# A change to a kernel

A Trainium2 kernel in raw Bass. Each change is traced through the code before it is run; then its result is given, and at the end why.

## The inputs

The reference program's inputs, by name, type and shape:

~~~text
x: float32 [12500, 128]
src: int32 [412500]
dst: int32 [412500]
edge_attr_64: float32 [412500, 64]
L0_gnn_W_in: float32 [128, 128]
L0_gnn_b_in: float32 [128]
L0_gnn_W_out: float32 [128, 128]
L0_gnn_b_out: float32 [128]
L0_gnn_w_ih: float32 [384, 256]
L0_gnn_w_hh: float32 [384, 128]
L0_gnn_b_ih: float32 [384]
L0_gnn_b_hh: float32 [384]
L1_gnn_W1: float32 [320, 128]
L1_gnn_b1: float32 [128]
L1_gnn_W2: float32 [128, 128]
L1_gnn_b2: float32 [128]
L1_gnn_Wa: float32 [64, 1]
L1_gnn_ba: float32 [1]
~~~

## The kernel

This version passes the check below. Parts that the changes do not touch are left out, as marked.

~~~python
import concourse.bass as bass
from concourse import mybir
import numpy as np
F32 = mybir.dt.float32
I32 = mybir.dt.int32
BF16 = mybir.dt.bfloat16
ALU = mybir.AluOpType
ACT = mybir.ActivationFunctionType
AXX = mybir.AxisListType.X
P = 128
N, D, E, BOND = 12500, 128, 412500, 64
NB = -(-N // P)
# ... lines 13 to 15 left out
BK = HU * HV
TP = 125
TT = E // TP
assert TP * TT == E and BK >= NB
RING = 16
# ... lines 21 to 24 left out
assert SLOTS >= (E + NB * (P - 1)) // P
SG = 27
SCOLS = P * SG
assert SCOLS >= SLOTS + RING
HS = SLOTS // 2
SIDE = HS * P
A_TURNS, B_TURNS = 112, 110
S_TURNS = A_TURNS + B_TURNS
assert A_TURNS * RING >= (SIDE + NB * (P - 1)) // P
assert B_TURNS * RING >= (E - SIDE + 2 * NB * (P - 1)) // P
SG_S = A_TURNS * RING // P
S_COLS = 2 * P * SG_S
assert S_COLS >= S_TURNS * RING + RING
QW = 4
QUADROWS = QW * P
QPS = 5
QSTEPS = HS // HALF
QSIDE = QSTEPS // 2 * QPS
assert QSIDE >= (SIDE + NB * (QUADROWS - 1)) // QUADROWS
assert QSIDE >= (E - SIDE + NB * (P - 1) + NB * (QUADROWS - 1)) // QUADROWS
SG_Q = 5
Q_COLS = QSIDE + P * SG_Q
assert P * SG_Q >= QSIDE + QPS
MIX = 16
assert MIX >= HALF + QPS and (QSTEPS + 1) * MIX <= S_COLS
HC, CG = 110, 5
HSTEPS = TT // HC
assert HSTEPS * HC == TT and HSTEPS % 2 == 0 and HC % CG == 0 and CG * HU <= P
PT = 10
PIECES = 3 * D
XW = PIECES // 2
IDS = BOND
XS = IDS + 2
REC = XS + D + 1
WIN = REC - BOND
SRC_NONE, DST_NONE = NB * P, 16000
# ... lines 61 to 66 stand in the diff
CROWS = 110
RINGW = 8800
class Chain:
    def __init__(self, engine, sem):
        self.engine, self.sem, self.base, self.turn, self.per, self.n = engine, sem, 0, 0, 0, 0
    def loop(self, turn, per):
        self.turn, self.per, self.n = turn, per, 0
    def end(self, turns):
        assert self.n == self.per, (self.n, self.per)
        self.base += turns * self.per
        self.turn, self.per, self.n = 0, 0, 0
    def mark(self, instruction):
        instruction.then_inc(self.sem, 1)
        self.n += 1
        if self.per == 0:
            self.base += 1
            self.n = 0
            return self.base
        return self.n
    def wait(self, mark=None):
        if self.per == 0:
            self.engine.wait_ge(self.sem, self.base if mark is None else mark)
        else:
            mark = self.n if mark is None else mark
            self.engine.wait_ge(self.sem, self.turn * self.per + (self.base + mark))
    def link(self, instruction):
        self.mark(instruction)
        self.wait()
class Core:
    def __init__(self, nc, ins, out):
        self.nc, self.ins, self.out = nc, ins, out
        def sb(name, shape, dt=F32):
            return nc.alloc_sbuf_tensor(name, shape, dt)
        self.consts = sb("consts", [P, 3 * P + SG + SG_S + SG_Q])
        self.iota = self.consts[:, 0:P]
        self.ident = self.consts[:, P:2 * P]
# ... lines 103 to 106 left out
        self.before = sb("before", [P, P], BF16)
        self.after = sb("after", [P, P], BF16)
        self.ident_b = sb("ident_b", [P, P], BF16)
        self.ones = sb("ones", [P, P], BF16)
        self.ones_f = sb("ones_f", [P, P])
# ... lines 112 to 115 left out
        self.p3_b = self.p3_flat.bitcast(BF16).rearrange("p (b d) -> p b d", d=PIECES)
        self.acc = sb("acc", [P, NB + 1, D + 1])
        self.acc_flat = self.acc[:, :, :].rearrange("p a b -> p (a b)")
        self.ring = sb("ring", [P, RINGW])
# ... lines 120 to 129 left out
        self.sum_out = self.p3_flat[:, 0:(NB + 1) * (D + 1)].rearrange("p (b d) -> p b d", d=D + 1)
        self.spare = self.p3_flat[:, (NB + 1) * (D + 1):(NB + 1) * XW]
        self.bank = [nc.alloc_psum_tensor(f"bank{n}", [P, 512], F32) for n in range(8)]
        self.iota_p = self.bank[7][:, 0:P]
        def dram(name, shape, dt=F32):
            return nc.dram_tensor(name, shape, dt).ap()
# ... lines 136 to 138 left out
        self.x_pad = dram("x_padded", [NPAD, D])
# ... lines 140 to 151 left out
    def part(self, first, words):
        return self.ring[:, first:first + words]
    def sem(self, name):
        self.stage_sems.append(self.nc.alloc_semaphore(name))
        return self.stage_sems[-1]
    def sems(self, name, n):
        return [self.sem(f"{name}{k}") for k in range(n)]
    def weight(self, n, width=D, part=P):
        return self.w[0:part, n * D:n * D + width]
W_IN, W_OUT, W_IH1, W_IH2, W_HH, W_1A, W_1B, W_2, W_1C, W_A = 0, 1, 2, 5, 8, 11, 12, 13, 14, 15
B_IH, B_HH, B_1 = 0, 3, 6
def load_constants_and_count(c):
    nc, ins = c.nc, c.ins
# ... lines 165 to 167 left out
    s_flag, s_cs, s_step, s_viol = c.sem("flag_sum"), c.sem("counts_copied"), c.sem("count_steps"), c.sem("violations")
# ... lines 169 to 173 left out
    after = scratch[:, 7000:7000 + TT // 2].bitcast(BF16)
# ... lines 175 to 189 left out
    with nc.Block() as block:
        @block.sync
        def _(sp):
            sp.dma_start(raw[:, 0, 0:TT], ins["src"].rearrange("(p t) -> p t", p=TP)).then_inc(s_ids, 16)
            sp.dma_start(raw[:, 1, 0:TT], ins["dst"].rearrange("(p t) -> p t", p=TP)).then_inc(s_ids, 16)
            sp.wait_ge(s_fill, 1)
            with nc.allow_non_contiguous_dma(reason="one id per partition"):
                sp.dma_start(raw[0:TP - 1, 1, TT:TT + 1],
                             ins["dst"].rearrange("(p t) -> p t", p=TP)[1:TP, 0:1]).then_inc(s_edge, 16)
            sp.wait_ge(s_pads, 1)
            sp.dma_start(c.ids_d[E:E + P, :], pad_ids).then_inc(s_out, 16)
            for edges in c.edges:
                sp.dma_start(edges[SIDE:SIDE + QUADROWS, :].rearrange("(p k) r -> p k r", k=QW),
                             blank.unsqueeze(1).to_broadcast([P, QW, REC])).then_inc(s_out, 16)
            sp.dma_start(c.bond_d[E:E + P, :], blank_x[:, 0:BOND]).then_inc(s_out, 16)
            sp.dma_start(c.x_pad[N:NPAD, :], blank_x[0:NPAD - N, :]).then_inc(s_out, 16)
# ... lines 206 to 296 left out
def make_slot_tables(c, jobs, label):
    nc = c.nc
    s_in, s_step, s_made, s_out = (c.sem(label + "_counts_in"), c.sem(label + "_steps"), c.sem(label + "_made"),
# ... lines 300 to 304 left out
    upto, zero, rest = c.part(0, BK), c.part(128, BK), c.part(256, BK)
    with nc.Block() as block:
# ... lines 307 to 321 left out
        def _(dve):
            step = Chain(dve, s_step)
            step.link(nc.vector.memset(zero, 0.0))
            for k, (row, slotno, tables, col, limit, shift_by) in enumerate(jobs):
# ... lines 326 to 329 left out
                nodes = c.part(512, sg).bitcast(BF16)[:, 0:sg]
# ... lines 331 to 357 left out
def sort_by_dst(c):
    nc = c.nc
    s_step, s_h, s_rank, s_pos = c.sem("sort_steps"), c.sem("sort_hot"), c.sem("sort_ranks"), c.sem("sort_positions")
    s_run, s_go, s_bond = c.sem("sort_run_in"), c.sem("sort_go"), c.sem("sort_bonds_in")
# ... lines 362 to 439 left out
    s_in, s_hi, s_rem, s_mid, s_low, s_zero = (c.sem("x_in"), c.sem("x_high"), c.sem("x_rest"), c.sem("x_mid"),
                                               c.sem("x_low"), c.sem("x_zero"))
# ... lines 442 to 485 left out
def sum_in_first(c):
    nc = c.nc
    s_tab, s_ready, s_zero, s_step, s_go = (c.sem("p_tables"), c.sem("p_iota"), c.sem("p_zeroed"), c.sem("p_steps"),
                                            c.sem("p_go"))
# ... lines 490 to 493 left out
    PAIRS, BANKS, W = RING // 2, 4, D + 1
    gath = c.part(0, RING * W).rearrange("p (k r) -> p k r", k=RING)
    top = RING * W
# ... lines 497 to 630 left out
def sort_records(c):
    nc = c.nc
    s_tab, s_run, s_first, s_step = c.sem("r_tables"), c.sem("r_run_in"), c.sem("r_first"), c.sem("r_steps")
    s_ids, s_bond, s_sc = c.sems("r_ids_in", RING), c.sems("r_bonds_in", RING), c.sems("r_scattered", RING)
    s_idf, s_hot, s_t, s_tc = c.sem("r_ids_read"), c.sem("r_hot"), c.sem("r_turned"), c.sem("r_turned_copied")
    s_rank, s_read, s_x, s_xv, s_pos, s_go = (c.sem("r_ranks"), c.sem("r_ranks_read"), c.sem("r_x_done"),
                                              c.sem("r_x_copied"), c.sem("r_positions"), c.sem("r_go"))
    QUADS, BK1 = RING // QUAD, NB + 1
    rec = c.part(0, RING * REC).rearrange("p (k r) -> p k r", k=RING)
    top = RING * REC
# ... lines 641 to 659 left out
    turned = [c.bank[1 + n][:, 0:QUAD * P // 2].bitcast(BF16).rearrange("p (k b) -> p k b", k=QUAD) for n in range(2)]
    found = [c.bank[3 + n][:, :].rearrange("p (k d) -> p k d", k=QUAD) for n in range(2)]
    with nc.Block() as block:
# ... lines 663 to 696 left out
        def _(dve):
# ... lines 698 to 719 left out
            def place(i, q):
                g, ks = q // 2, slice(QUAD * q, QUAD * (q + 1))
                dve.wait_ge(s_rank, i * QUADS + (q + 1))
                for j in range(QUAD):
                    nc.vector.tensor_tensor_reduce(
                        junk[:, j, :], ranks[:, j, :], hist[g][:, QUAD * q % HALF + j, :], 1.0, 0.0, ALU.mult, ALU.add,
                        posf[:, q, j:j + 1]).then_inc(s_read, 1)
                for k in range(QUAD * q, QUAD * (q + 1)):
                    dve.wait_ge(s_sc[k], 16 * i)
                dve.wait_ge(s_read, i * RING + QUAD * (q + 1))
                nc.vector.tensor_copy(pos[:, ks], posf[:, q, :]).then_inc(s_pos, 1)
# ... lines 731 to 739 left out
        def _(pe):
# ... lines 741 to 743 left out
            def count(weights, j, q):
                hot_src = hist[q // 2][:, QUAD * q % HALF + j, :]
                return nc.tensor.matmul(ranks[:, j, :], weights[:, :], hot_src, start=False, stop=False,
                                        skip_group_check=True)
# ... lines 748 to 823 left out
def sum_rest(c):
    nc = c.nc
    s_zero, s_step, s_go = c.sem("s_zeroed"), c.sem("s_steps"), c.sem("s_go")
# ... lines 827 to 830 left out
    PAIRS, IN_BANKS, W = RING // 2, 2, D + 1
    GROUPS = ((0, 3), (3, QPS))
    gath = c.part(0, RING * W).rearrange("p (k r) -> p k r", k=RING)
    top = RING * W
# ... lines 835 to 845 left out
    with nc.Block() as block:
        @block.sync
        def _(sp):
            def load_ids(u, g):
                starts = slot_values(c, mybir.EngineType.SP, D_STARTS, u * HALF + HS, HALF)
                sp.wait_ge(s_idx, u + 1)
                for k, start in zip(range(g * HALF, (g + 1) * HALF), starts):
                    sp.dma_start(ids[:, k, :], c.ids_d[bass.ds(start, P), :]).then_inc(s_ids[g], 16)
# ... lines 854 to 872 left out
        def _(dve):
            step = Chain(dve, s_step)
            nc.vector.memset(gath[:, :, D:W], 1.0).then_inc(s_zero, 1)
            nc.vector.memset(c.sum_out, 0.0).then_inc(s_zero, 1)
            dve.wait_ge(s_zero, 2)
            def prepare_in(i, g, ahead=0):
                a, b = g * HALF, (g + 1) * HALF
                dve.wait_ge(s_ids[g], i * (16 * HALF) + 16 * HALF * (ahead + 1))
# ... lines 881 to 883 left out
                step.wait()
                nc.vector.tensor_tensor(hot_in[:, a:b, :], lo_in.unsqueeze(2).to_broadcast([P, HALF, P]),
                                        c.iota_p.unsqueeze(1).to_broadcast([P, HALF, P]), ALU.is_equal).then_inc(s_hot_in, 1)
            def prepare_out(i, g, h, ahead=0):
                a, b = GROUPS[h]
                lo = lo_out[:, a * QW:b * QW]
                dve.wait_ge(s_win[2 * g + h], i * (16 * (b - a)) + 16 * (b - a) * (ahead + 1))
# ... lines 891 to 897 left out
            def add_in(u, r, blocks):
                dve.wait_ge(s_agg_in, u * (PAIRS // 2) + (PAIRS + r + 1))
                for k in range(2 * r, 2 * r + 2):
                    to = c.acc[:, bass.ds(blocks[k], 1), :].rearrange("p o d -> p (o d)")
                    dve.wait_ge(s_acc_in, u * HALF + (k + 2 * IN_BANKS))
                    nc.vector.tensor_tensor(to, in_bank[r % IN_BANKS][:, k % 2 * W:(k % 2 + 1) * W], to,
                                            ALU.add).then_inc(s_acc_in, 1)
            def add_out(u, j, blocks):
                dve.wait_ge(s_agg_out, u * QPS + (2 * QPS + j + 1))
                to = c.sum_out[:, bass.ds(blocks[HALF + j], 1), :].rearrange("p o d -> p (o d)")
                dve.wait_ge(s_acc_out, u * QPS + (j + QPS))
                nc.vector.tensor_tensor(to, out_bank[j], to, ALU.add).then_inc(s_acc_out, 1)
# ... lines 910 to 933 left out
        def _(pool):
            pool.wait_ge(s_zero, 2)
            with pool.Fori(0, HS // RING) as i:
                for g in range(2):
                    pool.wait_ge(s_idx, i * 2 + (g + 3))
                    pool.wait_ge(s_agg_in, i * PAIRS + PAIRS // 2 * (g + 1))
                    pool.sem_inc(s_go, 1)
                    for k in range(g * HALF, (g + 1) * HALF):
                        pool.indirect_dma_start(
                            out=gath[:, k, 0:D], out_offset=None, in_=c.ins["x"],
# ... lines 944 to 946 left out
        def _(pe):
            pe.sem_inc(s_idx, 2)
            pe.sem_inc(s_agg_in, PAIRS)
            pe.sem_inc(s_agg_out, 2 * QPS)
            pe.sem_inc(s_acc_in, 2 * IN_BANKS)
            pe.sem_inc(s_acc_out, QPS)
            pe.wait_ge(s_zero, 2)
            def sum_out(u, g, j):
                for h, (a, b) in enumerate(GROUPS):
                    if j == a:
                        pe.wait_ge(s_hot_out, u * 2 + (h + 1))
                pe.wait_ge(s_acc_out, u * QPS + (j + 1))
                for k in range(QW):
                    last = nc.tensor.matmul(out_bank[j], hot_out[:, j * QW + k, :], win[:, g * QPS + j, k, 2:2 + W],
                                            start=(k == 0), stop=(k == QW - 1))
                last.then_inc(s_agg_out, 1)
            def sum_in(i, g, r):
                u = 2 * i + g
                if r == 0:
                    pe.wait_ge(s_hot_in, u + 1)
                pe.wait_ge(s_acc_in, u * HALF + (2 * r + 2))
                for k in range(2 * r, 2 * r + 2):
                    pe.wait_ge(s_g[g * HALF + k], 16 * i + 16)
                    last = nc.tensor.matmul(in_bank[r % IN_BANKS][:, k % 2 * W:(k % 2 + 1) * W], hot_in[:, g * HALF + k, :],
                                            gath[:, g * HALF + k, :], start=True, stop=True)
                last.then_inc(s_agg_in, 1)
            with pe.Fori(0, QSTEPS // 2) as i:
                for g in range(2):
                    u = 2 * i + g
                    sum_out(u, g, 0)
                    sum_in(i, g, 0)
                    sum_out(u, g, 1)
                    sum_out(u, g, 2)
                    sum_in(i, g, 1)
                    sum_out(u, g, 3)
                    sum_in(i, g, 2)
                    sum_out(u, g, 4)
                    sum_in(i, g, 3)
# ... lines 985 to 1037 stand in the diff
            step = Chain(dve, s_step)
# ... lines 1039 to 1130 stand in the diff
            nc.tensor.matmul(c.bank[2][:, 0:3 * D], col_in, c.weight(W_IH1, 3 * D), start=True, stop=False,
                             skip_group_check=True)
            nc.tensor.matmul(c.bank[2][:, 0:3 * D], col_out, c.weight(W_IH2, 3 * D), start=False, stop=False,
                             skip_group_check=True)
            nc.tensor.matmul(c.bank[2][:, 0:2 * D], third, row(B_HH, 2 * D), start=False, stop=False,
                             skip_group_check=True)
# ... lines 1137 to 1218 stand in the diff
                for n in range(2):
                    b = 2 * i + n
# ... lines 1221 to 1227 stand in the diff
                pool.wait_ge(s_hout[n], 8 * NB)
                pool.wait_ge(s_qout[n], 8 * NB)
def messages(c):
    nc = c.nc
    s_zero, s_step, s_go = c.sem("m_zeroed"), c.sem("m_steps"), c.sem("m_go")
    s_ld, s_g = c.sems("m_loaded", RING), c.sems("m_gathered", RING)
    s_idx, s_hot, s_t, s_tc, s_x = c.sem("m_index"), c.sem("m_onehot"), c.sem("m_transposed"), c.sem("m_t_copied"), c.sem("m_pre_done")
    s_pre, s_w, s_msg, s_agg, s_acc = c.sem("m_pre_added"), c.sem("m_weights"), c.sem("m_msg"), c.sem("m_sum_done"), c.sem("m_added")
    EW = BOND + 2
    top = RING * EW
    edge = c.part(0, top).rearrange("p (k r) -> p k r", k=RING)
    gath = c.part(top, RING * (D + 1)).rearrange("p (k d) -> p k d", d=D + 1)
    top += RING * (D + 1)
    msg = c.part(top, RING * (D + 1)).rearrange("p (k d) -> p k d", d=D + 1)
    top += RING * (D + 1)
    onehot = c.part(top, RING * P).rearrange("p (k d) -> p k d", d=P)
    top += RING * P
    hot_t = [c.part(top + n * (QUAD * P // 2), QUAD * P // 2).bitcast(BF16) for n in range(2)]
    top += QUAD * P
    bond_t = [c.part(top + n * QUAD * P, QUAD * P)[0:BOND, :] for n in range(2)]
    assert top + 2 * QUAD * P <= RINGW
    lo = [c.small[:, 16 + 8 * g:24 + 8 * g] for g in range(2)]
    gidx = [c.small[:, 64 + 8 * g:72 + 8 * g].bitcast(I32) for g in range(2)]
    t_bank, b_bank, x_bank, sums = c.bank[0:2], c.bank[2:4], c.bank[4:6], c.bank[6:8]
    PAIRS, QUADS = RING // 2, RING // QUAD
    with nc.Block() as block:
        @block.sync
        def _(sp):
            for edges, first, last in ((c.edges[0], 0, A_TURNS), (c.edges[1], A_TURNS, S_TURNS + 1)):
                with sp.Fori(first, last) as i:
                    for g in range(2):
                        starts = slot_values(c, mybir.EngineType.SP, S_STARTS, i * RING + g * HALF, HALF)
                        for k, start in zip(range(g * HALF, (g + 1) * HALF), starts):
                            if k % QUAD == 0:
                                sp.wait_ge(s_t, i * QUADS + (k // QUAD + 1))
                            sp.dma_start(edge[:, k, :], edges[bass.ds(start, P), 0:EW]).then_inc(s_ld[k], 16)
        def find(dve, step, i, g):
# ... lines 1265 to 1268 left out
            step.link(nc.vector.tensor_tensor(lo[g], edge[:, a:b, IDS], c.blk_s[:, bass.ds(i * RING + a, HALF)],
                                              ALU.subtract))
# ... lines 1271 to 1275 left out
        def _(dve):
            step = Chain(dve, s_step)
            nc.vector.memset(c.acc[:, :, :], 0.0).then_inc(s_zero, 1)
            nc.vector.memset(gath[:, :, D:D + 1], 0.0).then_inc(s_zero, 1)
            nc.vector.memset(c.p3[:, NB, :], 0.0).then_inc(s_zero, 1)
            dve.wait_ge(s_zero, 3)
# ... lines 1282 to 1285 left out
            def add_gathered(i, q):
# ... lines 1287 to 1289 left out
                for h in range(2):
                    rows = gath[:, QUAD * q + 2 * h:QUAD * q + 2 * h + 2, :]
                    x = x_bank[h][:, 0:2 * (D + 1)].rearrange("p (k d) -> p k d", k=2)
                    nc.vector.tensor_tensor(rows[:, :, 0:D], x[:, :, 0:D], rows[:, :, 0:D], ALU.add).then_inc(s_pre, 1)
                    nc.vector.tensor_copy(rows[:, :, D], x[:, :, D]).then_inc(s_pre, 1)
            add_gathered(0, 0)
            with dve.Fori(0, S_TURNS) as i:
                step.loop(i, 2)
                def add_sums(q):
                    for r in range(2 * q, 2 * q + 2):
                        dve.wait_ge(s_agg, i * PAIRS + (r + 1))
                        for j in range(2):
                            k = 2 * r + j
                            dst = c.acc[:, bass.ds(blocks[k % HALF], 1), :].rearrange("p o d -> p (o d)")
                            nc.vector.tensor_tensor(dst, sums[r % 2][:, j * (D + 1):(j + 1) * (D + 1)], dst,
                                                    ALU.add).then_inc(s_acc, 1)
# ... lines 1306 to 1324 left out
        def _(pool):
            pool.wait_ge(s_zero, 3)
            def gather(i, q):
# ... lines 1328 to 1331 left out
                pool.sem_inc(s_go, 1)
# ... lines 1333 to 1342 left out
        def _(pe):
            pe.sem_inc(s_t, QUADS)
            pe.sem_inc(s_msg, RING)
            pe.sem_inc(s_acc, 4)
            pe.sem_inc(s_pre, 4)
            pe.wait_ge(s_zero, 3)
            def transposes(i, q, first=False):
                pe.wait_ge(s_hot, i * RING + QUAD * (q + 1))
                if not first:
                    pe.wait_ge(s_tc, i * (2 * QUADS) + 2 * (q - 1))
                for j in range(QUAD):
                    pe.wait_ge(s_ld[QUAD * q + j], 16 * i + 16)
                for j in range(QUAD):
                    nc.tensor.transpose(t_bank[q % 2][:, j * P:(j + 1) * P], onehot[:, QUAD * q + j, :], c.ident)
                for j in range(QUAD):
                    last = nc.tensor.transpose(b_bank[q % 2][0:BOND, j * P:(j + 1) * P],
                                               edge[:, QUAD * q + j, 0:BOND], c.ident)
                last.then_inc(s_t, 1)
            def products(i, q):
                blocks = slot_values(c, mybir.EngineType.PE, S_BLOCKS, i * RING + QUAD * q, QUAD)
                pe.wait_ge(s_tc, i * (2 * QUADS) + 2 * (q + 1))
                for j in range(QUAD):
                    if j % 2 == 0:
                        pe.wait_ge(s_pre, i * (4 * QUADS) + (4 * q + j + 2))
                    out = x_bank[j // 2][:, (j % 2) * (D + 1):(j % 2 + 1) * (D + 1)]
                    bond, hot = bond_t[q % 2][:, j * P:(j + 1) * P], hot_t[q % 2][:, j * P:(j + 1) * P]
                    nc.tensor.matmul(out, bond, c.weight(W_1C, D + 1, BOND), start=True, stop=False,
                                     skip_group_check=True)
                    p = c.p3_b[:, bass.ds(blocks[j], 1), :].rearrange("p o d -> p (o d)")
                    nc.tensor.matmul(out[:, 0:D], hot, p[:, 0:D], start=False, stop=False, skip_group_check=True)
                    nc.tensor.matmul(out[:, 0:D], hot, p[:, D:2 * D], start=False, stop=False,
                                     skip_group_check=True)
                    last = nc.tensor.matmul(out[:, 0:D], hot,
p[:, 2 * D:3 * D],
                                            start=False, stop=True, skip_group_check=True)
                last.then_inc(s_x, 1)
# ... lines 1379 to 1397 left out
        def _(act):
# ... lines 1399 to 1406 left out
            with act.Fori(0, S_TURNS) as i:
                def message(q):
# ... lines 1409 to 1411 left out
                    nc.scalar.activation(weights, gath[:, QUAD * q:QUAD * (q + 1), D], ACT.Sigmoid,
                                         bias=c.ba[:, :]).then_inc(s_w, 1)
                    act.wait_ge(s_w, i * QUADS + (q + 1))
                    for j in range(QUAD):
                        k = QUAD * q + j
                        nc.scalar.activation(msg[:, k, 0:D], gath[:, k, 0:D], ACT.Relu,
                                             scale=msg[:, k, D:D + 1]).then_inc(s_msg, 1)
# ... lines 1419 to 1421 left out
def finish(c):
    nc = c.nc
    s_go = c.sem("go5")
    s_step, s_in, s_t, s_tc, s_y2, s_y, s_var, s_std = (c.sem("f_steps"), c.sems("f_in", 2), c.sem("f_t"), c.sem("f_tc"),
                                                       c.sem("f_prod"), c.sem("f_y"), c.sem("f_var"), c.sem("f_std"))
    s_sum = c.sem("f_sums")
    msg, o = c.part(2064, RING * (D + 1)).rearrange("p (k d) -> p k d", d=D + 1), c.part(4128, 2048)
    nodes = c.p3[:, :, 0:D]
    sums = [msg[:, 6 + n, 0:D] for n in range(2)]
# ... lines 1431 to 1433 left out
    t1 = msg[:, 5, 0:D]
    turned, product = c.bank[0:2], c.bank[2:4]
    mv = o[:, 0:2 * NB].rearrange("p (b k) -> p b k", k=2)
    rstd = o[:, 256:256 + NB]
    st, st2 = o[:, 400:406], o[:, 416:418]
# ... lines 1439 to 1455 left out
            def transpose(b, n):
                pe.wait_ge(s_sum, b + 1)
                pe.wait_ge(s_tc, b + 1)
                nc.tensor.transpose(turned[n][:, 0:P], sums[n], c.ident).then_inc(s_t, 1)
# ... lines 1460 to 1519 left out
def kernel(x, src, dst, edge_attr_64, L0_gnn_W_in, L0_gnn_b_in, L0_gnn_W_out, L0_gnn_b_out, L0_gnn_w_ih,
# ... lines 1521 to 1539 left out
    given, ins = {}, {}
    for name, array in arrays.items():
        given[f"in_{name}"] = np.ascontiguousarray(array)
        ins[name] = nc.dram_tensor(f"in_{name}", array.shape, mybir.dt.from_np(array.dtype), kind="ExternalInput").ap()
# ... lines 1544 to 1546 left out
~~~

## The check

Each version is built for the chip and then run in the instruction-level simulator with its race detector on. The run must end, and the outputs must be finite and agree with the reference within bounds. A version can fail by a data race, a semaphore race, a deadlock, NaN or inf, wrong values, a read of memory that it has not written, or a refusal by the build. The simulator fills memory that was never written with NaN and refuses most reads of bytes that still belong to an earlier tile.

## Change 1, to the kernel above

~~~diff
--- before.py
+++ after.py
@@ -61,6 +61,8 @@
 COPIES = 5
 SPARTS = 4
 assert TURNS % SPARTS == 0
+XSLOTS = 7
+assert NB % (2 * XSLOTS) == 0
 XPARTS = 7
 XB = NB // XPARTS
 assert XB * XPARTS == NB
@@ -985,53 +987,70 @@
 def node_update(c):
     nc, ins = c.nc, c.ins
     s_go, s_tab = c.sem("go3"), c.sem("n_tables")
-    s_in, s_step, s_m, s_t, s_tc = c.sems("n_in", 2), c.sem("n_steps"), c.sem("n_means"), c.sem("n_transposed"), c.sem("n_copied")
+    s_in, s_step, s_t, s_tc = c.sems("n_in", XSLOTS), c.sem("n_steps"), c.sem("n_transposed"), c.sem("n_copied")
     s_zero, s_col, s_fold, s_folded = c.sem("n_zeroed"), c.sem("n_bias_in"), c.sem("n_folds"), c.sem("n_folds_copied")
+    s_bias, s_biases, s_rc, s_mean = c.sem("n_bias_pieces"), c.sems("n_bias_rows", 3), c.sem("n_counts"), c.sem("n_means")
     s_gate, s_sig, s_pre, s_tanh = c.sem("n_gates"), c.sem("n_sig"), c.sem("n_pre"), c.sem("n_tanh")
     s_y, s_var, s_std, s_h, s_ht, s_htc = c.sem("n_y"), c.sem("n_var"), c.sem("n_std"), c.sem("n_h"), c.sem("n_ht"), c.sem("n_htc")
-    s_pq, s_pc, s_qc, s_hout, s_qout = c.sem("n_pq"), c.sem("n_p_copied"), c.sem("n_q_copied"), c.sems("n_h_out", 2), c.sems("n_q_out", 2)
-    s_split = c.sem("n_split")
-    g, m, o = c.part(0, 2064), c.part(2064, RING * (D + 1)), c.part(4128, 2048)
-    msg = m.rearrange("p (k d) -> p k d", d=D + 1)
+    s_pq, s_high, s_q, s_rem, s_mid, s_low = (c.sem("n_pq"), c.sem("n_p_high"), c.sem("n_q_copied"), c.sem("n_p_rest"),
+                                              c.sem("n_p_mid"), c.sem("n_p_low"))
+    s_hout, s_qout = c.sems("n_h_out", 2), c.sems("n_q_out", 2)
     W = D + 1
-    node_sum = c.sum_out
+    top = [0]
+    def place(words, part=P, dt=F32):
+        top[0] += words
+        return c.part(top[0] - words, words)[0:part, :].bitcast(dt)
+    xs = [place(D) for _ in range(XSLOTS)]
+    m_in, m_out = ([place(D) for _ in range(2)] for _ in range(2))
+    m_t = [place(3 * P) for _ in range(2)]
+    has_t = [place(P // 2, 9, BF16) for _ in range(2)]
+    rz = [place(2 * D) for _ in range(2)]
+    t1, t2, t3, keep, drop = (place(D) for _ in range(5))
+    col_in, col_out = place(D), place(D)
+    third = place(P, 1)
+    bias, rest = place(4 * D, 3), place(4 * D, 3)
+    rows9 = place(2 * D, 9, BF16)
+    piece = [place(2 * D, 3, BF16) for _ in range(2)]
+    b1_rest, b1_rows = place(D, 1), place(D // 2, 3, BF16)
+    b1_piece = [place(D // 2, 1, BF16) for _ in range(2)]
+    has = place((NB + 1) * 9 // 2 + 1, P, BF16)[:, 0:(NB + 1) * 9].rearrange("p (b c k) -> p b c k", c=3, k=3)
+    rc_in, rc_out = place(NB + 1), place(NB + 1)
+    mv = place(2 * (NB + 1)).rearrange("p (b k) -> p b k", k=2)
+    rstd = place(NB + 1)
+    st, st2 = place(6), place(2)
+    h1, hT, q, rem = ([place(D) for _ in range(2)] for _ in range(4))
+    assert top[0] <= RINGW
     nodes = c.acc[:, :, 0:D]
-    mx = [g[:, 2 * W + 256 * n:2 * W + 256 * (n + 1)] for n in range(2)]
-    m_out = [g[:, 2 * W + 512 + D * n:2 * W + 512 + D * (n + 1)] for n in range(2)]
-    m_t = [g[:, 2 * W + 768 + 4 * P * n:2 * W + 768 + 4 * P * (n + 1)] for n in range(2)]
-    xs = [m[:, D * n:D * (n + 1)] for n in range(2)]
-    rz = [m[:, 2 * D * (n + 1):2 * D * (n + 2)] for n in range(2)]
-    t1, t2, t3, col_in, col_out = (m[:, D * n:D * (n + 1)] for n in range(6, 11))
-    mv = o[:, 0:2 * (NB + 1)].rearrange("p (b k) -> p b k", k=2)
-    rstd = o[:, 256:256 + NB + 1]
-    st, st2 = o[:, 400:406], o[:, 416:418]
-    rcs = [o[:, 424 + 2 * n:426 + 2 * n] for n in range(2)]
-    h1 = [msg[:, n, 0:D] for n in range(2)]
-    hT = [msg[:, 2 + n, 0:D] for n in range(2)]
-    bias, third = o[:, 512:1024], o[0:1, 1024:1024 + P]
-    q = [msg[:, 4 + n, 0:D] for n in range(2)]
-    pf, rem = msg[:, 10, 0:D], msg[:, 11, 0:D]
-    gates, cand = c.bank[2:4], c.bank[4:6]
-    one = c.ones_f[0:1, 0:P]
+    turned, gates, cand = c.bank[0:2], c.bank[2:4], c.bank[4:6]
     row = lambda n, width=D: c.rows[0:1, n * D:n * D + width]
+    flat = lambda ap: ap.rearrange("p o d -> p (o d)")
+    TURN, TURNS_N = 2 * XSLOTS, NB // (2 * XSLOTS)
     with nc.Block() as block:
         @block.sync
         def _(sp):
+            sp.wait_ge(s_zero, 4)
+            with nc.allow_non_contiguous_dma(reason="one value per partition"):
+                sp.dma_start(col_in[:, 0:1], ins["b_in"]).then_inc(s_col, 16)
+                sp.dma_start(col_out[:, 1:2], ins["b_out"]).then_inc(s_col, 16)
+            for n in range(XSLOTS):
+                sp.dma_start(xs[n], c.x_pad[n * P:(n + 1) * P, :]).then_inc(s_in[n], 16)
             sp.dma_start(c.tab[S_STARTS:S_STARTS + 1, :], c.s_tables[0]).then_inc(s_tab, 16)
             sp.dma_start(c.tab[S_BLOCKS:S_BLOCKS + 1, :], c.s_tables[1]).then_inc(s_tab, 16)
             sp.dma_start(c.blk_s[:, :], c.s_tables[2].to_broadcast([P, S_COLS])).then_inc(s_tab, 16)
-            sp.wait_ge(s_zero, 6)
-            with nc.allow_non_contiguous_dma(reason="one value per partition"):
-                sp.dma_start(col_in[:, 0:1], ins["b_in"]).then_inc(s_col, 16)
-                sp.dma_start(col_out[:, 1:2], ins["b_out"]).then_inc(s_col, 16)
-            def load(b, n):
+            for k, at in ((1, 0), (2, 1), (3, 2)):
+                sp.wait_ge(s_bias, 2 * k)
+                source, b1_source = ((piece[0], b1_piece[0]), (piece[1], b1_piece[1]), (piece[0], b1_piece[0]))[at]
+                sp.dma_start(rows9[3 * at:3 * at + 3, :], source).then_inc(s_biases[at], 16)
+                sp.dma_start(b1_rows[at:at + 1, :], b1_source).then_inc(s_biases[at], 16)
+            def reload(i, j):
+                b = i * TURN + j
                 sp.wait_ge(s_y, b + 1)
-                sp.dma_start(xs[n], c.x_pad[bass.ds(b * P, P), :]).then_inc(s_in[n], 16)
-            with sp.Fori(0, NB // 2) as i:
-                for n in range(2):
-                    load(2 * i + n, n)
-            sp.wait_ge(s_y, NB + 1)
-            sp.dma_start(xs[0], c.x_pad[0:P, :]).then_inc(s_in[0], 16)
+                sp.dma_start(xs[j % XSLOTS], c.x_pad[bass.ds((b + XSLOTS) * P, P), :]).then_inc(s_in[j % XSLOTS], 16)
+            with sp.Fori(0, TURNS_N - 1) as i:
+                for j in range(TURN):
+                    reload(i, j)
+            for j in range(XSLOTS):
+                reload(TURNS_N - 1, j)
             sp.wait_ge(s_tab, 48)
         @block.vector
         def _(dve):
@@ -1039,92 +1058,91 @@
             nc.vector.memset(col_in, 0.0).then_inc(s_zero, 1)
             nc.vector.memset(col_out, 0.0).then_inc(s_zero, 1)
             nc.vector.memset(third, 0.0).then_inc(s_zero, 1)
-            for n in range(2):
-                nc.vector.memset(mx[n], 0.0).then_inc(s_zero, 1)
+            dve.wait_ge(s_zero, 3)
+            nc.vector.memset(third[:, 2:3], 1.0).then_inc(s_zero, 1)
+            nc.vector.memset(has, 1.0).then_inc(s_zero, 1)
+            step.mark(nc.vector.tensor_scalar(rc_in, c.acc[:, :, D], 1.0, None, ALU.max))
+            step.mark(nc.vector.tensor_scalar(rc_out, c.sum_out[:, :, D], 1.0, None, ALU.max))
             dve.wait_ge(s_zero, 5)
-            nc.vector.memset(third[:, 2:3], 1.0).then_inc(s_zero, 1)
-            for n in range(2):
-                nc.vector.memset(mx[n][:, D + 2:D + 3], 1.0).then_inc(s_zero, 1)
-            dve.wait_ge(s_zero, 8)
+            for k, sums in enumerate((c.acc, c.sum_out)):
+                nc.vector.tensor_scalar(has[:, :, :, k], sums[:, :, D:W].to_broadcast([P, NB + 1, 3]), 1.0, None,
+                                        ALU.min).then_inc(s_rc, 1)
+            step.wait()
+            nc.vector.reciprocal(rc_in, rc_in).then_inc(s_rc, 1)
+            nc.vector.reciprocal(rc_out, rc_out).then_inc(s_rc, 1)
             dve.wait_ge(s_fold, 1)
             nc.vector.tensor_copy(c.weight(W_IH1, 3 * D), c.bank[0][:, 0:3 * D]).then_inc(s_folded, 1)
             nc.vector.tensor_copy(c.weight(W_IH2, 3 * D), c.bank[1][:, 0:3 * D]).then_inc(s_folded, 1)
-            nc.vector.tensor_copy(bias[:, 0:3 * D], c.bank[2][:, 0:3 * D]).then_inc(s_folded, 1)
-            nc.vector.tensor_copy(bias[:, 3 * D:4 * D], c.bank[3][:, 0:D]).then_inc(s_folded, 1)
-            def means(b, n, turn):
-                into = c.acc[:, bass.ds(b, 1), :].rearrange("p o d -> p (o d)")
-                out = node_sum[:, bass.ds(b, 1), :].rearrange("p o d -> p (o d)")
-                rc = rcs[n]
-                dve.wait_ge(s_in[n], 16 * turn + 16)
-                dve.wait_ge(s_t, b + 1)
+            step.mark(nc.vector.tensor_copy(bias[:, 0:3 * D], c.bank[2][0:3, 0:3 * D]))
+            step.link(nc.vector.tensor_copy(bias[:, 3 * D:4 * D], c.bank[3][0:3, 0:D]))
+            nc.vector.tensor_copy(piece[0], bias).then_inc(s_bias, 1)
+            nc.vector.tensor_copy(b1_piece[0], row(B_1)).then_inc(s_bias, 1)
+            dve.wait_ge(s_bias, 2)
+            step.mark(nc.vector.tensor_tensor(rest, bias, piece[0], ALU.subtract))
+            step.link(nc.vector.tensor_tensor(b1_rest, row(B_1), b1_piece[0], ALU.subtract))
+            nc.vector.tensor_copy(piece[1], rest).then_inc(s_bias, 1)
+            nc.vector.tensor_copy(b1_piece[1], b1_rest).then_inc(s_bias, 1)
+            dve.wait_ge(s_bias, 4)
+            dve.wait_ge(s_biases[0], 32)
+            nc.vector.tensor_tensor(piece[0], rest, piece[1], ALU.subtract).then_inc(s_bias, 1)
+            nc.vector.tensor_tensor(b1_piece[0], b1_rest, b1_piece[1], ALU.subtract).then_inc(s_bias, 1)
+            def gru(i, j):
+                n, b, x = j % 2, i * TURN + j, xs[j % XSLOTS]
+                y = flat(nodes[:, bass.ds(b, 1), :])
+                dve.wait_ge(s_sig, b + 1)
+                step.link(nc.vector.tensor_tensor(t1, cand[n][:, 0:D], rz[n][:, 0:D], ALU.mult))
+                nc.vector.tensor_tensor(t2, gates[n][:, 2 * D:3 * D], t1, ALU.add).then_inc(s_pre, 1)
+                step.mark(nc.vector.scalar_tensor_tensor(keep, rz[n][:, D:2 * D], 1.0, x, ALU.add, ALU.mult))
+                dve.wait_ge(s_tanh, b + 1)
+                step.link(nc.vector.scalar_tensor_tensor(drop, rz[n][:, D:2 * D], 1.0, t3, ALU.subtract, ALU.mult))
+                nc.vector.tensor_tensor(y, keep, drop, ALU.subtract).then_inc(s_y, 1)
+                dve.wait_ge(s_y, b + 1)
                 dve.sem_inc(s_go, 1)
-                step.mark(nc.vector.tensor_scalar(rc[:, 0:1], into[:, D:D + 1], 1.0, None, ALU.max))
-                step.link(nc.vector.tensor_scalar(rc[:, 1:2], out[:, D:D + 1], 1.0, None, ALU.max))
-                step.link(nc.vector.reciprocal(rc, rc))
-                nc.vector.tensor_scalar(mx[n][:, 0:W], into, rc[:, 0:1], None, ALU.mult).then_inc(s_m, 1)
-                nc.vector.tensor_scalar(m_out[n], out[:, 0:D], rc[:, 1:2], None, ALU.mult).then_inc(s_m, 1)
-                nc.vector.tensor_scalar(mx[n][:, W:W + 1], out[:, D:D + 1], rc[:, 1:2], None, ALU.mult).then_inc(s_m, 1)
-            means(0, 0, 0)
-            with dve.Fori(0, NB // 2) as i:
-                step.loop(i, 18)
-                for n in range(2):
-                    b = 2 * i + n
-                    means(b + 1, 1 - n, i + n)
-                    x = xs[n]
-                    y = nodes[:, bass.ds(b, 1), :].rearrange("p o d -> p (o d)")
-                    dve.wait_ge(s_sig, b + 1)
-                    step.link(nc.vector.tensor_tensor(t1, cand[n][:, 0:D], rz[n][:, 0:D], ALU.mult))
-                    nc.vector.tensor_tensor(t2, gates[n][:, 2 * D:3 * D], t1, ALU.add).then_inc(s_pre, 1)
-                    dve.wait_ge(s_tanh, b + 1)
-                    step.link(nc.vector.tensor_tensor(t1, x, t3, ALU.subtract))
-                    step.link(nc.vector.tensor_tensor(t1, t1, rz[n][:, D:2 * D], ALU.mult))
-                    step.link(nc.vector.tensor_tensor(t1, t1, t3, ALU.add))
-                    nc.vector.tensor_tensor(y, x, t1, ALU.add).then_inc(s_y, 1)
-                    dve.wait_ge(s_y, b + 3)
-                    dve.sem_inc(s_go, 1)
-                    step.link(nc.vector.bn_stats(st, y))
-                    dve.sem_inc(s_go, 1)
-                    step.link(nc.vector.bn_aggr(st2, st))
-                    nc.vector.tensor_copy(mv[:, bass.ds(b, 1), :].rearrange("p o k -> p (o k)"), st2).then_inc(s_var, 1)
-                    dve.wait_ge(s_var, b + 1)
-            step.end(NB // 2)
-            dve.wait_ge(s_t, NB + 3)
+                step.link(nc.vector.bn_stats(st, y))
+                dve.sem_inc(s_go, 1)
+                step.link(nc.vector.bn_aggr(st2, st))
+                nc.vector.tensor_copy(flat(mv[:, bass.ds(b, 1), :]), st2).then_inc(s_var, 1)
+            with dve.Fori(0, TURNS_N - 1) as i:
+                step.loop(i, 5 * TURN)
+                for j in range(TURN):
+                    gru(i, j)
+            step.end(TURNS_N - 1)
+            for j in range(TURN):
+                gru(TURNS_N - 1, j)
+            dve.wait_ge(s_var, NB)
             nc.vector.memset(mv[:, NB, :], 0.0).then_inc(s_var, 1)
             dve.wait_ge(s_var, NB + 1)
             nc.vector.tensor_scalar(rstd, mv[:, :, 1], 1e-5, None, ALU.add).then_inc(s_var, 1)
             dve.wait_ge(s_std, 1)
             step.link(nc.vector.reciprocal(rstd, rstd))
             def normalise(b, n, turn):
-                y = nodes[:, bass.ds(b, 1), :].rearrange("p o d -> p (o d)")
                 if not isinstance(turn, int):
                     dve.wait_ge(s_hout[n], 16 * turn)
-                dve.wait_ge(s_ht, b + 1)
-                dve.sem_inc(s_go, 1)
-                nc.vector.tensor_scalar(h1[n], y, mv[:, bass.ds(b, 1), 0], rstd[:, bass.ds(b, 1)],
-                                        ALU.subtract, ALU.mult).then_inc(s_h, 1)
-            normalise(0, 0, 0)
-            with dve.Fori(0, NB // 2) as i:
-                step.loop(i, 6)
+                    dve.wait_ge(s_ht, b - 1)
+                nc.vector.tensor_scalar(h1[n], flat(nodes[:, bass.ds(b, 1), :]), mv[:, bass.ds(b, 1), 0],
+                                        rstd[:, bass.ds(b, 1)], ALU.subtract, ALU.mult).then_inc(s_h, 1)
+            def split(b, n):
+                parts = flat(c.p3_b[:, bass.ds(b, 1), :])
+                dve.wait_ge(s_high, b + 1)
+                nc.vector.tensor_tensor(rem[n], c.bank[2 + n][:, 0:D], parts[:, 0:D], ALU.subtract).then_inc(s_rem, 1)
+            def lowest(b, n):
+                parts = flat(c.p3_b[:, bass.ds(b, 1), :])
+                dve.wait_ge(s_mid, b + 1)
+                nc.vector.tensor_tensor(parts[:, 2 * D:3 * D], rem[n], parts[:, D:2 * D], ALU.subtract).then_inc(s_low, 1)
+            for n in range(2):
+                normalise(n, n, 0)
+            with dve.Fori(0, NB // 2 - 1) as i:
                 for n in range(2):
-                    b = 2 * i + n
-                    normalise(b + 1, 1 - n, i + n)
-                    dve.wait_ge(s_qout[n], 16 * i)
-                    dve.wait_ge(s_pq, b + 3)
-                    dve.wait_ge(s_pc, b + 3)
-                    nc.vector.tensor_copy(q[n], c.bank[2 + n][:, D:2 * D]).then_inc(s_qc, 1)
-                    parts = c.p3_b[:, bass.ds(b, 1), :].rearrange("p o d -> p (o d)")
-                    step.link(nc.vector.tensor_copy(parts[:, 0:D], pf))
-                    step.link(nc.vector.tensor_tensor(rem, pf, parts[:, 0:D], ALU.subtract))
-                    step.link(nc.vector.tensor_copy(parts[:, D:2 * D], rem))
-                    nc.vector.tensor_tensor(parts[:, 2 * D:3 * D], rem, parts[:, D:2 * D], ALU.subtract).then_inc(s_split, 1)
-                    dve.wait_ge(s_split, b + 1)
-            step.end(NB // 2)
+                    split(2 * i + n, n)
+                    normalise(2 * i + (n + 2), n, i + 1)
+                    lowest(2 * i + n, n)
+            for n in range(2):
+                split(NB - 2 + n, n)
+                lowest(NB - 2 + n, n)
+            dve.wait_ge(s_low, NB)
         @block.tensor
         def _(pe):
-            pe.sem_inc(s_m, 6)
-            for ring in (s_t, s_tc, s_gate, s_pre, s_y):
-                pe.sem_inc(ring, 2)
-            pe.wait_ge(s_zero, 8)
+            pe.wait_ge(s_zero, 4)
             pe.wait_ge(s_col, 32)
             nc.tensor.matmul(c.bank[0][:, 0:3 * D], c.weight(W_IN), c.weight(W_IH1, 3 * D), start=True, stop=True)
             nc.tensor.matmul(c.bank[1][:, 0:3 * D], c.weight(W_OUT), c.weight(W_IH2, 3 * D), start=True, stop=True)
@@ -1137,82 +1155,133 @@
             nc.tensor.matmul(c.bank[2][:, 0:3 * D], third, row(B_IH, 3 * D), start=False, stop=True,
                              skip_group_check=True)
             nc.tensor.matmul(c.bank[3][:, 0:D], third, row(B_HH + 2), start=True, stop=True).then_inc(s_fold, 1)
-            def transposes(b, n):
-                pe.wait_ge(s_m, 3 * b + (3 + 6))
-                pe.wait_ge(s_tc, b + 1)
-                nc.tensor.transpose(c.bank[n][:, 0:P], mx[n][:, 0:D], c.ident)
-                nc.tensor.transpose(c.bank[n][:, P:2 * P], m_out[n], c.ident)
-                nc.tensor.transpose(c.bank[n][:, 2 * P:3 * P], mx[n][:, D:2 * D], c.ident)
-                nc.tensor.transpose(c.bank[n][:, 3 * P:4 * P], xs[n], c.ident).then_inc(s_t, 1)
-            pe.wait_ge(s_folded, 4)
+            def transposes(i, j):
+                n, b = j % 2, i * TURN + j
+                pe.wait_ge(s_mean, 2 * b + 2)
+                pe.wait_ge(s_in[j % XSLOTS], i * 32 + 16 * (j // XSLOTS + 1))
+                pe.wait_ge(s_tc, 2 * b + 2)
+                nc.tensor.transpose(turned[n][:, 0:P], m_in[n], c.ident)
+                nc.tensor.transpose(turned[n][:, P:2 * P], m_out[n], c.ident)
+                nc.tensor.transpose(turned[n][:, 2 * P:3 * P], xs[j % XSLOTS], c.ident)
+                nc.tensor.matmul(turned[n][0:9, 3 * P:4 * P], has[:, bass.ds(b, 1), :, :].rearrange("p o c k -> p (o c k)"),
+                                 c.ident_b[:, :], start=True, stop=True).then_inc(s_t, 1)
+            pe.sem_inc(s_tc, 4)
+            pe.sem_inc(s_pre, 2)
+            pe.wait_ge(s_folded, 2)
+            pe.wait_ge(s_bias, 2)
+            pe.wait_ge(s_rc, 4)
             transposes(0, 0)
-            with pe.Fori(0, NB // 2) as i:
-                for n in range(2):
-                    b = 2 * i + n
-                    pe.wait_ge(s_pre, b + 1)
-                    pe.wait_ge(s_tc, b + 3)
-                    in_t, out_t, has_t, x_t = (m_t[n][:, k * P:(k + 1) * P] for k in range(4))
-                    nc.tensor.matmul(gates[n][:, 0:3 * D], in_t, c.weight(W_IH1, 3 * D), start=True, stop=False,
-                                     skip_group_check=True)
-                    nc.tensor.matmul(gates[n][:, 0:3 * D], out_t, c.weight(W_IH2, 3 * D), start=False, stop=False,
-                                     skip_group_check=True)
-                    nc.tensor.matmul(gates[n][:, 0:2 * D], x_t, c.weight(W_HH, 2 * D), start=False, stop=False,
-                                     skip_group_check=True)
-                    nc.tensor.matmul(gates[n][:, 0:3 * D], has_t, bias[:, 0:3 * D], start=False, stop=True,
-                                     skip_group_check=True)
-                    nc.tensor.matmul(cand[n][:, 0:D], x_t, c.weight(W_HH + 2), start=True, stop=False)
-                    nc.tensor.matmul(cand[n][:, 0:D], has_t, bias[:, 3 * D:4 * D], start=False, stop=True).then_inc(s_gate, 1)
-                    transposes(b + 1, 1 - n)
-            pe.wait_ge(s_tc, NB + 3)
-            for ring in (s_ht, s_htc, s_pq, s_pc, s_qc):
-                pe.sem_inc(ring, 2)
+            for at in range(3):
+                pe.wait_ge(s_biases[at], 32)
+            def gate(i, j):
+                n, b = j % 2, i * TURN + j
+                pe.wait_ge(s_pre, b + 1)
+                pe.wait_ge(s_tc, 2 * b + 6)
+                in_t, out_t, x_t = (m_t[n][:, k * P:(k + 1) * P] for k in range(3))
+                nc.tensor.matmul(gates[n][:, 0:3 * D], in_t, c.weight(W_IH1, 3 * D), start=True, stop=False,
+                                 skip_group_check=True)
+                nc.tensor.matmul(gates[n][:, 0:3 * D], out_t, c.weight(W_IH2, 3 * D), start=False, stop=False,
+                                 skip_group_check=True)
+                nc.tensor.matmul(gates[n][:, 0:2 * D], x_t, c.weight(W_HH, 2 * D), start=False, stop=False,
+                                 skip_group_check=True)
+                nc.tensor.matmul(gates[n][:, 0:3 * D], has_t[n], rows9[:, 0:3 * D], start=False, stop=True,
+                                 skip_group_check=True)
+                nc.tensor.matmul(cand[n][:, 0:D], x_t, c.weight(W_HH + 2), start=True, stop=False)
+                nc.tensor.matmul(cand[n][:, 0:D], has_t[n], rows9[:, 3 * D:4 * D], start=False,
+                                 stop=True).then_inc(s_gate, 1)
+            with pe.Fori(0, TURNS_N - 1) as i:
+                for j in range(TURN):
+                    transposes(i + (j + 1) // TURN, (j + 1) % TURN)
+                    gate(i, j)
+            for j in range(TURN):
+                if j + 1 < TURN:
+                    transposes(TURNS_N - 1, j + 1)
+                gate(TURNS_N - 1, j)
+            pe.sem_inc(s_htc, 2)
             def transpose(b, n):
                 pe.wait_ge(s_h, b + 1)
                 pe.wait_ge(s_htc, b + 1)
-                nc.tensor.transpose(c.bank[n][:, 0:P], h1[n], c.ident).then_inc(s_ht, 1)
+                nc.tensor.transpose(turned[n][:, 0:P], h1[n], c.ident).then_inc(s_ht, 1)
+            def products(b, n):
+                pe.wait_ge(s_htc, b + 3)
+                if not isinstance(b, int) or b > 1:
+                    pe.wait_ge(s_rem, b - 1)
+                    pe.wait_ge(s_q, b - 1)
+                nc.tensor.matmul(c.bank[2 + n][:, 0:D], hT[n], c.weight(W_1A), start=True, stop=False)
+                nc.tensor.matmul(c.bank[2 + n][:, 0:D], c.ones[0:3, :], b1_rows, start=False, stop=True)
+                nc.tensor.matmul(c.bank[4 + n][:, 0:D], hT[n], c.weight(W_1B), start=True, stop=True).then_inc(s_pq, 1)
             transpose(0, 0)
-            with pe.Fori(0, NB // 2) as i:
+            for n in range(2):
+                transpose(n + 1, 1 - n)
+                products(n, n)
+            with pe.Fori(1, NB // 2 - 1) as i:
                 for n in range(2):
-                    b = 2 * i + n
-                    pq = c.bank[2 + n]
-                    pe.wait_ge(s_qc, b + 1)
-                    pe.wait_ge(s_pc, b + 1)
-                    pe.wait_ge(s_htc, b + 3)
-                    nc.tensor.matmul(pq[:, 0:D], hT[n], c.weight(W_1A), start=True, stop=False)
-                    nc.tensor.matmul(pq[:, 0:D], one, row(B_1), start=False, stop=True)
-                    nc.tensor.matmul(pq[:, D:2 * D], hT[n], c.weight(W_1B), start=True, stop=True).then_inc(s_pq, 1)
-                    transpose(b + 1, 1 - n)
+                    transpose(2 * i + (n + 1), 1 - n)
+                    products(2 * i + n, n)
+            transpose(NB - 1, 1)
+            for n in range(2):
+                products(NB - 2 + n, n)
         @block.scalar
         def _(act):
+            def scale(b, n):
+                act.wait_ge(s_t, b + 1)
+                for to, sums, rc in ((m_in[n], c.acc, rc_in), (m_out[n], c.sum_out, rc_out)):
+                    nc.scalar.activation(to, flat(sums[:, bass.ds(b, 1), 0:D]), ACT.Copy,
+                                         scale=rc[:, bass.ds(b, 1)]).then_inc(s_mean, 1)
             def copy(b, n):
+                act.wait_ge(s_t, b + 3)
                 act.wait_ge(s_gate, b + 1)
-                act.wait_ge(s_t, b + 3)
-                nc.scalar.copy(m_t[n], c.bank[n][:, 0:4 * P]).then_inc(s_tc, 1)
+                nc.scalar.copy(m_t[n], turned[n][:, 0:3 * P]).then_inc(s_tc, 1)
+                nc.scalar.copy(has_t[n], turned[n][0:9, 3 * P:4 * P]).then_inc(s_tc, 1)
+            act.sem_inc(s_t, 2)
+            act.sem_inc(s_gate, 2)
+            act.wait_ge(s_rc, 4)
+            for n in range(2):
+                scale(n, n)
             copy(0, 0)
-            with act.Fori(0, NB // 2) as i:
-                for n in range(2):
-                    b = 2 * i + n
-                    act.wait_ge(s_gate, b + 3)
-                    act.wait_ge(s_y, b + 1)
-                    nc.scalar.activation(rz[n], gates[n][:, 0:2 * D], ACT.Sigmoid).then_inc(s_sig, 1)
+            def gate(i, j, ahead):
+                n, b = j % 2, i * TURN + j
+                if ahead > 0:
                     copy(b + 1, 1 - n)
-                    act.wait_ge(s_pre, b + 3)
-                    act.wait_ge(s_y, b + 2)
-                    nc.scalar.activation(t3, t2, ACT.Tanh).then_inc(s_tanh, 1)
+                if ahead > 1:
+                    scale(b + 2, n)
+                act.wait_ge(s_gate, b + 3)
+                nc.scalar.activation(rz[n], gates[n][:, 0:2 * D], ACT.Sigmoid).then_inc(s_sig, 1)
+                act.wait_ge(s_pre, b + 3)
+                nc.scalar.activation(t3, t2, ACT.Tanh).then_inc(s_tanh, 1)
+            with act.Fori(0, TURNS_N - 1) as i:
+                for j in range(TURN):
+                    gate(i, j, 2)
+            for j in range(TURN):
+                gate(TURNS_N - 1, j, TURN - 1 - j)
             act.wait_ge(s_var, NB + 2)
             nc.scalar.activation(rstd, rstd, ACT.Sqrt).then_inc(s_std, 1)
             def copy_h(b, n):
+                act.wait_ge(s_ht, b + 1)
+                if not isinstance(b, int) or b > 1:
+                    act.wait_ge(s_pq, b - 1)
+                nc.scalar.copy(hT[n], turned[n][:, 0:P]).then_inc(s_htc, 1)
+            def pieces(i, n):
+                b = 2 * i + n
+                parts = flat(c.p3_b[:, bass.ds(b, 1), :])
                 act.wait_ge(s_pq, b + 1)
-                act.wait_ge(s_ht, b + 3)
-                nc.scalar.copy(hT[n], c.bank[n][:, 0:P]).then_inc(s_htc, 1)
+                nc.scalar.copy(parts[:, 0:D], c.bank[2 + n][:, 0:D]).then_inc(s_high, 1)
+                if not isinstance(i, int) or i:
+                    act.wait_ge(s_qout[n], 16 * i)
+                nc.scalar.copy(q[n], c.bank[4 + n][:, 0:D]).then_inc(s_q, 1)
+                act.wait_ge(s_rem, b + 1)
+                nc.scalar.copy(parts[:, D:2 * D], rem[n]).then_inc(s_mid, 1)
             copy_h(0, 0)
-            with act.Fori(0, NB // 2) as i:
+            for n in range(2):
+                copy_h(n + 1, 1 - n)
+                pieces(0, n)
+            with act.Fori(1, NB // 2 - 1) as i:
                 for n in range(2):
-                    b = 2 * i + n
-                    act.wait_ge(s_pq, b + 3)
-                    act.wait_ge(s_split, b)
-                    nc.scalar.copy(pf, c.bank[2 + n][:, 0:D]).then_inc(s_pc, 1)
-                    copy_h(b + 1, 1 - n)
+                    copy_h(2 * i + (n + 1), 1 - n)
+                    pieces(i, n)
+            copy_h(NB - 1, 1)
+            for n in range(2):
+                pieces(NB // 2 - 1, n)
         @block.gpsimd
         def _(pool):
             with pool.Fori(0, NB // 2) as i:
@@ -1221,7 +1290,7 @@
                     pool.wait_ge(s_h, b + 1)
                     pool.sem_inc(s_go, 1)
                     pool.dma_start(c.h_dram[bass.ds(b * P, P), :], h1[n]).then_inc(s_hout[n], 16)
-                    pool.wait_ge(s_qc, b + 3)
+                    pool.wait_ge(s_q, b + 1)
                     pool.sem_inc(s_go, 1)
                     pool.dma_start(c.q_dram[bass.ds(b * P, P), :], q[n]).then_inc(s_qout[n], 16)
             for n in range(2):
~~~

### Trace

1. Hunks, with NB = 98, TURN = 14, TURNS_N = 7.
- Constants: XSLOTS = 7, and 98 % 14 = 0.
- Layout: `place` carves the ring; new `xs[7]`, `has`, `has_t`, `rows9`, `piece`, `b1_*`, `rc_*`, `keep`, `drop`, `rem[2]`; new semaphores.
- SP: seven preloads, six bias-row DMAs on `s_biases`, `reload` on `s_y`.
- DVE: counts, bias split, new `gru`, `normalise`/`split`/`lowest`; the per-block `s_var` wait is removed.
- PE: pre-increments moved, 9-row `has` matmul, Q into banks 4+n.
- ACT: `scale`, two-part `copy`, `pieces`; the `s_y` waits are removed.
- Pool: waits on `s_q`, b+1.

2. Space in words: 896+512+768+128+512+640+256+128+1024+256+512+128+64+128+446+198+198+99+8+1024 = 7925, or 31,700 bytes against RINGW = 35,200 bytes. The assert holds. `piece` and `rows9` have 512 bf16 columns, matching `bias`; `b1_rows` is [3,128].

3. Set-up. `s_zero` 4 covers `col_in`, `col_out` and `third`; DVE waits for 5 before writing `has[:, :, :, k]`. `step.wait()` at base 2 covers both `max` results before the reciprocals. `s_rc` 4 is awaited by ACT and PE. Can PE overwrite the fold banks early? `pe.wait_ge(s_folded, 2)` frees banks 0 and 1. `pe.wait_ge(s_bias, 2)` follows the `step.link` on the bank 2/3 copies, which frees those.

4. Bias pieces. SP waits for `s_bias` 2, 4, 6. The third piece reuses `piece[0]` while DMA 0 may read it: `dve.wait_ge(s_biases[0], 32)` precedes that write, and 32 is the full count of both DMAs. Row 3·at+k of `rows9` is piece `at` of bias row k; `has` flattens "(c k)" to the same index 3c+k. `min(count,1)` equals the old count·rc, and k = 2 keeps the memset 1.0. PE waits 32 on all three before `gate`.

5. x slots. Block b = 14i+j is use 2i + j//7 of slot j%7, needing 16·(use+1): b=0 needs 16, b=7 needs 32, b=14 needs 48, b=97 needs 224, as `i * 32 + 16 * (j // XSLOTS + 1)` gives. Reloads run b = 0..90, fetching blocks 7..97. Each waits for `s_y` b+1, which has no pre-increment now, so y(b) is done; that follows `keep` and, through s_t, s_tc, s_gate and s_sig, the PE transpose of that slot. DVE's read of `x` inherits the load through the same chain.

6. First-phase rings. With `s_t` +2, `scale(b)` at b+1 means transposes b−2 are done, and `copy(b)` at b+3 means transposes b. With `s_tc` +4, 2b+2 is both copies of b−2 and 2b+6 both copies of b. `s_gate` b+1 frees `m_t` and `has_t`. `s_pre` b+1 frees `gates[n]` and `cand[n]`. Orders: PE T0, T1, G0, T2, G1; ACT scale0, scale1, copy0, copy1, scale2, sig0, tanh0. T2 needs scale2 and copy0, both issued earlier, so no cycle forms. In the tail, ahead = 1 at b=96 copies 97, and the last scale is 97 at b=95. Each pre-increment precedes the first real increment through this chain.

7. Removed `s_y` waits on ACT. Sigmoid(b) rewrites `rz[n]`, read by gru(b−2). ACT has waited for `s_pre` b+2, which is t2(b−1), issued after DVE's `wait_ge(s_y, b-1)`. Tanh(b) rewrites `t3` after t2(b), itself after the `s_y` wait of b−1. Both are ordered. DVE reads `gates[n]` only after `s_sig`, and ACT's next sigmoid on that bank follows `s_pre`, so in this phase ACT and DVE never read that bank unordered.

8. Removed `s_var` wait. `bn_aggr(st2, st)` of block b overwrites what the `tensor_copy` into `mv` of b−1 reads. Between them DVE waits on the completion of later instructions of its own (the `t1`, `drop` and `bn_stats` links among them). The Trainium skill, "PSUM — Partial Sum Buffer", states that the VectorE queue is strict FIFO, so these awaited later instructions stand behind the copy. The skill's warning on VectorE concerns a back-to-back read-after-write, and this pair is neither adjacent nor of that kind. Marks per `gru` are t1, keep, drop, stats, aggr = 5, matching `5 * TURN`.

9. Values. Old y = x + t3 + z(x − t3) = (1+z)x + (1−z)t3. New keep − drop = (z+1)x − (z−1)t3, the same expression. The `has` matmul with `start=True` clears bits in `turned[n]`, where nothing accumulates afterwards. `gates` starts with a full-width `start=True` and the K=9 matmul adds. `split` has one PSUM input. All new PSUM writes are fp32.

10. Second phase. `normalise(b)` for b = 2i+n+2 waits `s_hout[n]` 16(i+1), the store of b−2, and `s_ht` b−1, the transpose of b−2; b reaches 97 at i = 47. With `s_htc` +2, `transpose` frees `turned[n]` and `products` sees `hT[n]`. `s_rem` b−1 and `s_q` b−1 free banks 2+n and 4+n. `split` reads bank 2+n only after `s_high`. Products 0 and 1 skip those waits, but `s_h` follows every gru, so first-phase readers are finished. Cycle test: T2 needs h2, which follows split0, which needs P0, and P0 precedes T2; h2 also needs pool's first store, gated only by `s_h` 1. T3 needs h3, after split1 and store 1, which needs q0. All are reachable. PE and ACT both end on 96, 97; pool's 784 = 49·16.

11. `rem[n]` reuse. split(b) overwrites what mid(b−2) and lowest(b−2) read. `s_mid` b−1 covers the first. For the second, lowest(b−1) waits `s_mid` b, which follows `s_rem` b, the completion of split(b−1), issued after lowest(b−2): the FIFO argument of step 8 again. `q[n]` is held by `s_qout[n]` 16i. `parts` aliases `sum_out`, whose last reader, scale(97), lies before `s_std` in the chain.

12. The lines that fill `ident_b`, `ones` and `acc` block 98, and that size `x_pad`, are left out. On register-addressed `has` weights, a register-addressed `scale` on `ACT.Copy`, and the role of the dropped `s_go` increment, the Trainium skill does not say.

13. No printed line yields a certain fault. The riskiest accesses are the `st2` and `rem[n]` rewrites, closed by `step.link(... bn_stats ...)` and `dve.wait_ge(s_mid, b + 1)`. A build refusal over step 12's operands is the next possibility, a race report the one after. The forecast is a pass.

Verdict before the run: it passes the check (chance of passing: 72 in 100).

### Result

The version passed the check. It also gave the right result on a Trainium2 chip.

## Why change 1 passed

A near version failed with a data race:

~~~text
PsumBankConflict: PSUM bank conflict (core 0): DVE READ(bank2) and the earlier Activation READ(bank2) both use PSUM bank 2, partitions 0-31, and nothing orders them: the earlier instruction is Activation instruction #3120 and engine DVE is only synchronized with Activation instructions through #3119.
Prior Instruction I-9081 : ACT TensorCopy out=[dt.float32@ring_set+7413:[[8800, 128], [1, 128]]] in=[dt.float32@bank2_set+128:[[512, 128], [1, 128]]]  update:S[n_q_copied]++1
[cut]
~~~

From that version to this one:

~~~diff
--- before.py
+++ after.py
@@ -1208,8 +1208,7 @@
                     pe.wait_ge(s_rem, b - 1)
                     pe.wait_ge(s_q, b - 1)
-                nc.tensor.matmul(c.bank[2 + n][:, 0:2 * D], hT[n], c.weight(W_1A, 2 * D), start=True, stop=False,
-                                 skip_group_check=True)
-                nc.tensor.matmul(c.bank[2 + n][:, 0:D], c.ones[0:3, :], b1_rows, start=False, stop=True,
-                                 skip_group_check=True).then_inc(s_pq, 1)
+                nc.tensor.matmul(c.bank[2 + n][:, 0:D], hT[n], c.weight(W_1A), start=True, stop=False)
+                nc.tensor.matmul(c.bank[2 + n][:, 0:D], c.ones[0:3, :], b1_rows, start=False, stop=True)
+                nc.tensor.matmul(c.bank[4 + n][:, 0:D], hT[n], c.weight(W_1B), start=True, stop=True).then_inc(s_pq, 1)
             transpose(0, 0)
             for n in range(2):
@@ -1270,5 +1269,5 @@
                 if not isinstance(i, int) or i:
                     act.wait_ge(s_qout[n], 16 * i)
-                nc.scalar.copy(q[n], c.bank[2 + n][:, D:2 * D]).then_inc(s_q, 1)
+                nc.scalar.copy(q[n], c.bank[4 + n][:, 0:D]).then_inc(s_q, 1)
                 act.wait_ge(s_rem, b + 1)
                 nc.scalar.copy(parts[:, D:2 * D], rem[n]).then_inc(s_mid, 1)
~~~

The tightest place is the second phase, where `pieces` on ScalarE and `split` on VectorE both read PSUM for the same block. After `nc.scalar.copy(parts[:, 0:D], c.bank[2 + n][:, 0:D]).then_inc(s_high, 1)`, VectorE passes `dve.wait_ge(s_high, b + 1)` and reads `c.bank[2 + n][:, 0:D]`. ScalarE meanwhile goes on to the `q[n]` copy, which no wait orders with `split`.

The rule comes from the Trainium skill, "PSUM — Partial Sum Buffer": two engines on one bank and quadrant at once collide, read against read and disjoint columns included, with wrong data measured on trn2. The message applies the same rule.

In the near version Q lay in `c.bank[2 + n][:, D:2 * D]`. The message names the ScalarE side: I-9081 reads `bank2_set+128` and increments `n_q_copied`, as Activation instruction #3120, while DVE is synchronized only through #3119, likely the `s_high` copy. The DVE read of bank2 is likely `split`; its line is cut.

This version writes Q to `c.bank[4 + n][:, 0:D]` and copies `q[n]` from there, so the two unordered readers use different banks. `pe.wait_ge(s_rem, b - 1)` and `pe.wait_ge(s_q, b - 1)` keep the next matmuls off both banks until block b−2 has been read.

The trace in hindsight. Step 10 decided it: `split` after `s_high`, banks 2+n and 4+n freed by `s_rem` and `s_q`. It never tested the `q[n]` copy against `split`, the pair the near version broke, and step 13 ranked `st2` and `rem[n]` as riskiest instead.



Steps 8 and 11 rested on VectorE queue order plus waits on later instructions; the detector raised nothing on `st2` or `rem[n]`. Step 12 rested on left-out lines. The result settles its doubts: register-addressed `has` weights and the `ACT.Copy` scale built, and the two dropped `s_go` increments (those of `means` and `normalise`; step 12 counts one) broke nothing in the simulator or in the chip run.

To carry over. When a change moves a PSUM evacuation from VectorE to ScalarE or the reverse, list every reader of each bank and check that any two on different engines are either ordered, by a semaphore or a barrier, or in different banks or quadrants. Disjoint columns of one bank and quadrant do not separate them, even for two reads.
